# Whole DLRM tower in raw Bass: embedding gathers, pairwise bilinear interaction with split float32r products, and the three-layer MLP on five hand-synchronised engines

A Trainium2 kernel in raw Bass, reviewed for correctness before it was run.

## The reference

~~~python
import numpy as np
import jax
import jax.numpy as jnp
def _softmax(x, axis=-1):
    return jax.nn.softmax(x, axis=axis)
def _gelu(x):
    return jax.nn.gelu(x, approximate=True)
def _silu(x):
    return jax.nn.silu(x)
def _sigmoid(x):
    return jax.nn.sigmoid(x)
def _layernorm(x, axis=-1, eps=1e-05):
    m = jnp.mean(x, axis=axis, keepdims=True)
    v = jnp.var(x, axis=axis, keepdims=True)
    return (x - m) / jnp.sqrt(v + eps)
def _scatter_add(tgt, idx, src, axis=0):
    return tgt.at[idx].add(src)
def _segment_sum(src, seg, n):
    return jax.ops.segment_sum(src, seg, n)
kernel_name = 'mk_dlrm_tower_d1_rec_r8_cc7332'
def setup_inputs(seed: int=0):
    np.random.seed(seed)
    _w = jnp.asarray
    def _rec_inputs():
        import jax
        import jax.numpy as jnp
        _tk = jax.random.key(seed)
        dense_ctx = jax.random.normal(jax.random.fold_in(_tk, 190), (512, 16), jnp.float32)
        ids = jnp.stack([jax.random.randint(jax.random.fold_in(_tk, 200 + f), (512,), 0, v, jnp.int32) for f, v in enumerate([125000, 1000, 12500, 1000, 1250, 12500, 12500, 1000, 12500, 125000, 1250, 1250, 12500, 1250, 1000, 1000, 1250, 125000, 12500, 1000, 1000, 1250, 1250, 12500, 12500, 1250, 1000, 1000, 1000, 1000, 1250, 1000])], axis=1)
        tbl_0 = 0.05 * jax.random.normal(jax.random.fold_in(_tk, 500 + 0), (125000, 64), jnp.float32)
        tbl_1 = 0.05 * jax.random.normal(jax.random.fold_in(_tk, 500 + 1), (1000, 64), jnp.float32)
        tbl_2 = 0.05 * jax.random.normal(jax.random.fold_in(_tk, 500 + 2), (12500, 64), jnp.float32)
        tbl_3 = 0.05 * jax.random.normal(jax.random.fold_in(_tk, 500 + 3), (1000, 64), jnp.float32)
        tbl_4 = 0.05 * jax.random.normal(jax.random.fold_in(_tk, 500 + 4), (1250, 64), jnp.float32)
        tbl_5 = 0.05 * jax.random.normal(jax.random.fold_in(_tk, 500 + 5), (12500, 64), jnp.float32)
        tbl_6 = 0.05 * jax.random.normal(jax.random.fold_in(_tk, 500 + 6), (12500, 64), jnp.float32)
        tbl_7 = 0.05 * jax.random.normal(jax.random.fold_in(_tk, 500 + 7), (1000, 64), jnp.float32)
        tbl_8 = 0.05 * jax.random.normal(jax.random.fold_in(_tk, 500 + 8), (12500, 64), jnp.float32)
        tbl_9 = 0.05 * jax.random.normal(jax.random.fold_in(_tk, 500 + 9), (125000, 64), jnp.float32)
        tbl_10 = 0.05 * jax.random.normal(jax.random.fold_in(_tk, 500 + 10), (1250, 64), jnp.float32)
        tbl_11 = 0.05 * jax.random.normal(jax.random.fold_in(_tk, 500 + 11), (1250, 64), jnp.float32)
        tbl_12 = 0.05 * jax.random.normal(jax.random.fold_in(_tk, 500 + 12), (12500, 64), jnp.float32)
        tbl_13 = 0.05 * jax.random.normal(jax.random.fold_in(_tk, 500 + 13), (1250, 64), jnp.float32)
        tbl_14 = 0.05 * jax.random.normal(jax.random.fold_in(_tk, 500 + 14), (1000, 64), jnp.float32)
        tbl_15 = 0.05 * jax.random.normal(jax.random.fold_in(_tk, 500 + 15), (1000, 64), jnp.float32)
        tbl_16 = 0.05 * jax.random.normal(jax.random.fold_in(_tk, 500 + 16), (1250, 64), jnp.float32)
        tbl_17 = 0.05 * jax.random.normal(jax.random.fold_in(_tk, 500 + 17), (125000, 64), jnp.float32)
        tbl_18 = 0.05 * jax.random.normal(jax.random.fold_in(_tk, 500 + 18), (12500, 64), jnp.float32)
        tbl_19 = 0.05 * jax.random.normal(jax.random.fold_in(_tk, 500 + 19), (1000, 64), jnp.float32)
        tbl_20 = 0.05 * jax.random.normal(jax.random.fold_in(_tk, 500 + 20), (1000, 64), jnp.float32)
        tbl_21 = 0.05 * jax.random.normal(jax.random.fold_in(_tk, 500 + 21), (1250, 64), jnp.float32)
        tbl_22 = 0.05 * jax.random.normal(jax.random.fold_in(_tk, 500 + 22), (1250, 64), jnp.float32)
        tbl_23 = 0.05 * jax.random.normal(jax.random.fold_in(_tk, 500 + 23), (12500, 64), jnp.float32)
        tbl_24 = 0.05 * jax.random.normal(jax.random.fold_in(_tk, 500 + 24), (12500, 64), jnp.float32)
        tbl_25 = 0.05 * jax.random.normal(jax.random.fold_in(_tk, 500 + 25), (1250, 64), jnp.float32)
        tbl_26 = 0.05 * jax.random.normal(jax.random.fold_in(_tk, 500 + 26), (1000, 64), jnp.float32)
        tbl_27 = 0.05 * jax.random.normal(jax.random.fold_in(_tk, 500 + 27), (1000, 64), jnp.float32)
        tbl_28 = 0.05 * jax.random.normal(jax.random.fold_in(_tk, 500 + 28), (1000, 64), jnp.float32)
        tbl_29 = 0.05 * jax.random.normal(jax.random.fold_in(_tk, 500 + 29), (1000, 64), jnp.float32)
        tbl_30 = 0.05 * jax.random.normal(jax.random.fold_in(_tk, 500 + 30), (1250, 64), jnp.float32)
        tbl_31 = 0.05 * jax.random.normal(jax.random.fold_in(_tk, 500 + 31), (1000, 64), jnp.float32)
        _rk = jax.random.fold_in(_tk, 7)
        W_top1 = 0.0441942 * jax.random.normal(jax.random.fold_in(_tk, 801), (512, 512), jnp.float32)
        W_top2 = 0.0441942 * jax.random.normal(jax.random.fold_in(_tk, 802), (512, 256), jnp.float32)
        W_top3 = 0.0625 * jax.random.normal(jax.random.fold_in(_tk, 803), (256, 1), jnp.float32)
        b_top1 = jnp.zeros((512,), jnp.float32)
        b_top2 = jnp.zeros((256,), jnp.float32)
        return (dense_ctx, ids, tbl_0, tbl_1, tbl_2, tbl_3, tbl_4, tbl_5, tbl_6, tbl_7, tbl_8, tbl_9, tbl_10, tbl_11, tbl_12, tbl_13, tbl_14, tbl_15, tbl_16, tbl_17, tbl_18, tbl_19, tbl_20, tbl_21, tbl_22, tbl_23, tbl_24, tbl_25, tbl_26, tbl_27, tbl_28, tbl_29, tbl_30, tbl_31, W_top1, b_top1, W_top2, b_top2, W_top3)
    dense_ctx, ids, tbl_0, tbl_1, tbl_2, tbl_3, tbl_4, tbl_5, tbl_6, tbl_7, tbl_8, tbl_9, tbl_10, tbl_11, tbl_12, tbl_13, tbl_14, tbl_15, tbl_16, tbl_17, tbl_18, tbl_19, tbl_20, tbl_21, tbl_22, tbl_23, tbl_24, tbl_25, tbl_26, tbl_27, tbl_28, tbl_29, tbl_30, tbl_31, W_top1, b_top1, W_top2, b_top2, W_top3 = _rec_inputs()
    def _L0_rec_setup():
        import jax, jax.numpy as jnp
        import numpy as np
        FIELDS = 32
        EMBED = 64
        BATCH = 1024
        PAIR = FIELDS * (FIELDS - 1) // 2
        def _pair_ids(fields):
            pairs = np.array([(i, j) for i in range(fields - 1) for j in range(i + 1, fields)], dtype=np.int32)
            return (jnp.asarray(pairs[:, 0]), jnp.asarray(pairs[:, 1]))
        key = jax.random.key(seed)
        k1, k2 = jax.random.split(key)
        inputs = jax.random.normal(k1, (BATCH, FIELDS, EMBED), dtype=jnp.float32)
        w = 0.05 * jax.random.normal(k2, (PAIR, EMBED, EMBED), dtype=jnp.float32)
        return {'inputs': inputs, 'w': w}
    _L0_rec_all = _L0_rec_setup()
    _L0_rec_in = {k: v for k, v in _L0_rec_all.items() if k in ('w',)}
    del _L0_rec_all
    return {'dense_ctx': dense_ctx, 'ids': ids, 'tbl_0': tbl_0, 'tbl_1': tbl_1, 'tbl_2': tbl_2, 'tbl_3': tbl_3, 'tbl_4': tbl_4, 'tbl_5': tbl_5, 'tbl_6': tbl_6, 'tbl_7': tbl_7, 'tbl_8': tbl_8, 'tbl_9': tbl_9, 'tbl_10': tbl_10, 'tbl_11': tbl_11, 'tbl_12': tbl_12, 'tbl_13': tbl_13, 'tbl_14': tbl_14, 'tbl_15': tbl_15, 'tbl_16': tbl_16, 'tbl_17': tbl_17, 'tbl_18': tbl_18, 'tbl_19': tbl_19, 'tbl_20': tbl_20, 'tbl_21': tbl_21, 'tbl_22': tbl_22, 'tbl_23': tbl_23, 'tbl_24': tbl_24, 'tbl_25': tbl_25, 'tbl_26': tbl_26, 'tbl_27': tbl_27, 'tbl_28': tbl_28, 'tbl_29': tbl_29, 'tbl_30': tbl_30, 'tbl_31': tbl_31, 'W_top1': W_top1, 'b_top1': b_top1, 'W_top2': W_top2, 'b_top2': b_top2, 'W_top3': W_top3, 'L0_rec_w': _L0_rec_in['w']}
def reference(dense_ctx, ids, tbl_0, tbl_1, tbl_2, tbl_3, tbl_4, tbl_5, tbl_6, tbl_7, tbl_8, tbl_9, tbl_10, tbl_11, tbl_12, tbl_13, tbl_14, tbl_15, tbl_16, tbl_17, tbl_18, tbl_19, tbl_20, tbl_21, tbl_22, tbl_23, tbl_24, tbl_25, tbl_26, tbl_27, tbl_28, tbl_29, tbl_30, tbl_31, W_top1, b_top1, W_top2, b_top2, W_top3, L0_rec_w):
    import jax
    import jax.numpy as jnp
    def _L0_rec_ref(inputs, w):
        import jax, jax.numpy as jnp
        import numpy as np
        FIELDS = 32
        EMBED = 64
        BATCH = 1024
        PAIR = FIELDS * (FIELDS - 1) // 2
        def _pair_ids(fields):
            pairs = np.array([(i, j) for i in range(fields - 1) for j in range(i + 1, fields)], dtype=np.int32)
            return (jnp.asarray(pairs[:, 0]), jnp.asarray(pairs[:, 1]))
        ids_x, ids_y = _pair_ids(FIELDS)
        p = inputs[:, ids_x, :]
        q = inputs[:, ids_y, :]
        pw = jnp.einsum('bpi,pij->bpj', p, w)
        out = jnp.einsum('bpj,bpj->bp', pw, q)
        return out
    e = jnp.stack([tbl_0[ids[:, 0]], tbl_1[ids[:, 1]], tbl_2[ids[:, 2]], tbl_3[ids[:, 3]], tbl_4[ids[:, 4]], tbl_5[ids[:, 5]], tbl_6[ids[:, 6]], tbl_7[ids[:, 7]], tbl_8[ids[:, 8]], tbl_9[ids[:, 9]], tbl_10[ids[:, 10]], tbl_11[ids[:, 11]], tbl_12[ids[:, 12]], tbl_13[ids[:, 13]], tbl_14[ids[:, 14]], tbl_15[ids[:, 15]], tbl_16[ids[:, 16]], tbl_17[ids[:, 17]], tbl_18[ids[:, 18]], tbl_19[ids[:, 19]], tbl_20[ids[:, 20]], tbl_21[ids[:, 21]], tbl_22[ids[:, 22]], tbl_23[ids[:, 23]], tbl_24[ids[:, 24]], tbl_25[ids[:, 25]], tbl_26[ids[:, 26]], tbl_27[ids[:, 27]], tbl_28[ids[:, 28]], tbl_29[ids[:, 29]], tbl_30[ids[:, 30]], tbl_31[ids[:, 31]]], axis=1)
    z = _L0_rec_ref(e, L0_rec_w)
    z = z.reshape(z.shape[0], -1)
    h = jnp.concatenate([z, dense_ctx], axis=1)
    h = jnp.maximum(h @ W_top1 + b_top1, 0.0)
    h = jnp.maximum(h @ W_top2 + b_top2, 0.0)
    y = h @ W_top3
    return y
_drawn_inputs = setup_inputs
def setup_inputs(seed=0):
    import zlib
    import numpy as np
    out = dict(_drawn_inputs(seed))
    spreads = {'b_top1': (0.0, 0.1), 'b_top2': (0.0, 0.1)}
    factors = {'tbl_0': 6.385,
     'tbl_1': 6.276,
     'tbl_2': 6.088,
     'tbl_3': 6.251,
     'tbl_4': 4.962,
     'tbl_5': 6.122,
     'tbl_6': 5.944,
     'tbl_7': 5.289,
     'tbl_8': 5.962,
     'tbl_9': 5.735,
     'tbl_10': 6.242,
     'tbl_11': 5.129,
     'tbl_12': 5.207,
     'tbl_13': 5.271,
     'tbl_14': 5.662,
     'tbl_15': 5.547,
     'tbl_16': 5.424,
     'tbl_17': 6.175,
     'tbl_18': 5.146,
     'tbl_19': 5.368,
     'tbl_20': 5.792,
     'tbl_21': 5.583,
     'tbl_22': 5.76,
     'tbl_23': 6.19,
     'tbl_24': 6.027,
     'tbl_25': 5.515,
     'tbl_26': 5.587,
     'tbl_27': 6.062,
     'tbl_28': 5.813,
     'tbl_29': 5.884,
     'tbl_30': 5.893,
     'tbl_31': 5.97}
    for name, (base, spread) in spreads.items():
        noise = np.random.default_rng([zlib.crc32(name.encode()), seed]).standard_normal(out[name].shape)
        drawn = base * np.exp(spread * noise) if base else spread * noise
        out[name] = jnp.asarray(drawn.astype(out[name].dtype))
    for name, factor in factors.items():
        out[name] = (out[name] * factor).astype(out[name].dtype)
    return out
~~~

## The kernel

A first version; none has passed the check yet.

The kernel gathers 32 embeddings per sample and transposes them on the tensor engine. It forms every bilinear pair product as a matmul whose 128 contraction rows stack the high and low parts of w, run once against the high part of e_x and once against the low part, so that float32r keeps near-fp32 accuracy. The vector engine multiplies by the partner embeddings, and a sliding 0/1 selector matmul packs the sums into z rows, with the dense features in the sixteen spare rows. The MLP then runs in fp32, and all engines overlap through counted semaphores over rings for weights, embeddings and products.

~~~python
from contextlib import ExitStack
import numpy as np
import concourse.bass as bass
from concourse import mybir
F32 = mybir.dt.float32
F32R = mybir.dt.float32r
I32 = mybir.dt.int32
U32 = mybir.dt.uint32
ALU = mybir.AluOpType
ACT = mybir.ActivationFunctionType
P = 128
FIELDS = 32
EMB = 64
BATCH = 512
BCH = BATCH // P
DENSE = 16
H1, H2 = 512, 256
N1, N2 = H1 // P, H2 // P
BLOCKS = []
for _x in range(1, FIELDS):
    _ms = list(range((_x + 1) // 2))
    if len(BLOCKS) % 2:
        _last = BLOCKS[-1][1]
        _ms.remove(_last)
        _ms.insert(0, _last)
    BLOCKS += [(_x, _m) for _m in _ms]
NB = len(BLOCKS)
QUADS = NB // 4
ZCH = QUADS // 16
CH = 16
WCH = NB // CH
WCOLS = CH * P
QUADS_PER_W = CH // 4
assert NB == 256 and ZCH * P == FIELDS * (FIELDS - 1) // 2 + DENSE
FIRST = {x: min(n for n, b in enumerate(BLOCKS) if b[0] == x) // 4 for x in range(1, FIELDS)}
LAST = {x: max(n for n, b in enumerate(BLOCKS) if b[0] == x) // 4 for x in range(1, FIELDS)}
def half(n):
    x, m = BLOCKS[n]
    return 2 * m + 1 == x
def z_row(n, r):
    q, c = divmod(n, 4)
    return (q // 16) * P + 32 * c + 2 * (q % 16) + r
ER = 12
XR = 4
RAWR = 3
WSR = 6
AHEAD = 2
L_AHEAD = 2
L_DVE = 10
PREP = {0: -1}
for _x in range(1, FIELDS):
    PREP[_x] = max(-1, FIRST[_x] - AHEAD, LAST.get(_x - XR, -1), PREP[_x - 1])
    assert PREP[_x] < FIRST[_x]
PREPS = {q: [x for x in range(FIELDS) if PREP[x] == q] for q in range(-1, QUADS)}
def dlrm_tower(nc, tables, ids, w, dense, w1, b1, w2, b2, w3, ident, out):
    with ExitStack() as ctx:
        def sb(name, shape, dt=F32):
            return ctx.enter_context(nc.sbuf_tensor(name, shape, dt))
        def ps(name, shape):
            return ctx.enter_context(nc.psum_tensor(name, shape, F32))
        def sem(name):
            return ctx.enter_context(nc.semaphore(name))
        idx = sb("idx", [P, BCH, FIELDS], I32)
        identity = sb("identity", [P, P])
        emb = sb("emb", [P, ER, BCH, 2, EMB])
        eT = sb("eT", [P, FIELDS // 2, BATCH])
        xh = sb("xh", [P, XR, BATCH], F32R)
        xl = sb("xl", [P, XR, BATCH], F32R)
        raw = sb("raw", [P, RAWR, WCOLS])
        ws = sb("ws", [P, WSR, WCOLS], F32R)
        prod = sb("prod", [P, 2, 4, BATCH])
        select = sb("select", [P, 64])
        zT = sb("zT", [P, ZCH, BATCH])
        denseT = sb("denseT", [P, ZCH, BATCH])
        w1s = sb("w1s", [P, ZCH, H1])
        w2s = sb("w2s", [P, N1, H2])
        w3s = sb("w3s", [P, N2])
        b1s = sb("b1s", [P, N1])
        b2s = sb("b2s", [P, N2])
        h1 = prod[:, QUADS % 2, :, :]
        h2 = sb("h2", [P, N2, BATCH])
        y = sb("y", [1, BATCH])
        pu = ps("pu", [P, 4, BATCH])
        pt = ps("pt", [P, 2, BATCH])
        pz = ps("pz", [P, 2, BATCH])
        s_idx = sem("idx_in")
        s_ident = sem("identity_in")
        s_emb = [sem(f"emb_in{x}") for x in range(FIELDS)]
        s_raw = [sem(f"raw_in{i}") for i in range(RAWR)]
        s_mlp = sem("mlp_in")
        zeroed = sem("select_zeroed")
        selected = sem("select_ready")
        wh_ready = sem("w_high_ready")
        wl_dve = sem("w_low_by_vector")
        wl_pool = sem("w_low_by_gpsimd")
        e_twice = sem("e_twice")
        xt_ready = sem("transposed")
        xh_ready = sem("x_high_ready")
        et_ready = sem("eT_ready")
        xl_ready = sem("x_low_ready")
        u_ready = sem("u_ready")
        mult_done = sem("mult_done")
        sum_done = sem("sum_done")
        z_out = sem("z_in_sbuf")
        h1_ready = sem("h1_ready")
        h1_act = sem("h1_by_scalar")
        h1_dve = sem("h1_by_vector")
        h2_ready = sem("h2_ready")
        h2_act = sem("h2_by_scalar")
        h2_dve = sem("h2_by_vector")
        y_ready = sem("y_ready")
        y_out = sem("y_in_sbuf")
        stored = sem("stored")
        block = ctx.enter_context(nc.Block())
        def wl_wait(eng, k):
            if k < L_DVE:
                eng.wait_ge(wl_dve, k + 1)
            else:
                eng.wait_ge(wl_pool, k + 1 - L_DVE)
        @block.sync
        def _(sp):
            sp.dma_start(idx[:], ids).then_inc(s_idx, 16)
            sp.dma_start(identity[:], ident).then_inc(s_ident, 16)
            for k in range(WCH):
                if k >= RAWR:
                    sp.wait_ge(wh_ready, k - RAWR + 1)
                    wl_wait(sp, k - RAWR)
                for h in range(2):
                    sp.dma_start(raw[EMB * h:EMB * (h + 1), k % RAWR, :],
                                 w[:, k * WCOLS:(k + 1) * WCOLS]).then_inc(s_raw[k % RAWR], 16)
                if k == 5:
                    sp.dma_start(denseT[:], dense).then_inc(s_mlp, 16)
                    sp.dma_start(w1s[:], w1).then_inc(s_mlp, 16)
                    sp.dma_start(w2s[:], w2).then_inc(s_mlp, 16)
                    sp.dma_start(w3s[:], w3).then_inc(s_mlp, 16)
                    sp.dma_start(b1s[:], b1).then_inc(s_mlp, 16)
                    sp.dma_start(b2s[:], b2).then_inc(s_mlp, 16)
            sp.wait_ge(y_out, 1)
            sp.dma_start(out, y[:]).then_inc(stored, 16)
            sp.wait_ge(stored, 16)
        def low_part(eng, k, a, b):
            high = ws[EMB:P, k % WSR, a:b]
            return eng.tensor_tensor(high, raw[EMB:P, k % RAWR, a:b], high.bitcast(F32), ALU.subtract)
        @block.gpsimd
        def _(pool):
            pool.wait_ge(s_idx, 16)
            for x in range(FIELDS):
                if x >= ER:
                    pool.wait_ge(xt_ready, x - ER + 1)
                for c in range(BCH):
                    nc.gpsimd.indirect_dma_start(
                        out=emb[:, x % ER, c, 0, :], out_offset=None, in_=tables[x],
                        in_offset=bass.IndirectOffsetOnAxis(ap=idx[:, c, x:x + 1].bitcast(U32), axis=0),
                    ).then_inc(s_emb[x], 16)
            for x in range(FIELDS):
                pool.wait_ge(s_emb[x], 16 * BCH)
            for k in range(L_DVE, WCH):
                pool.wait_ge(wh_ready, k + 1)
                low_part(nc.gpsimd, k, 0, WCOLS).then_inc(wl_pool, 1)
        @block.scalar
        def _(act):
            def split_w(k):
                act.wait_ge(s_raw[k % RAWR], 32 * (k // RAWR + 1))
                if k >= WSR:
                    act.wait_ge(u_ready, 2 * QUADS_PER_W * (k - WSR + 1))
                nc.scalar.copy(ws[:, k % WSR, :], raw[:, k % RAWR, :]).then_inc(wh_ready, 1)
            def twice(x):
                act.wait_ge(s_emb[x], 16 * BCH)
                nc.scalar.copy(emb[:, x % ER, :, 1, :], emb[:, x % ER, :, 0, :]).then_inc(e_twice, 1)
            def prepare(x):
                act.wait_ge(xt_ready, x + 1)
                if x > 0:
                    if x > XR:
                        act.wait_ge(u_ready, 2 * (LAST[x - XR] + 1))
                    nc.scalar.copy(xh[:, x % XR, :], pt[:, x % 2, :]).then_inc(xh_ready, 1)
                h = slice(EMB * (x % 2), EMB * (x % 2) + EMB)
                nc.scalar.copy(eT[h, x // 2, :], pt[h, x % 2, :]).then_inc(et_ready, 1)
            done = 0
            for q in range(-1, QUADS):
                while done < WCH and QUADS_PER_W * (done - L_AHEAD - 1) <= q:
                    split_w(done)
                    done += 1
                for x in PREPS[q]:
                    if x == 0:
                        twice(0)
                    if x + 1 < FIELDS:
                        twice(x + 1)
                    prepare(x)
            act.wait_ge(s_mlp, 6 * 16)
            for n in range(0, N1, 2):
                act.wait_ge(h1_ready, n + 1)
                nc.scalar.activation(h1[:, n, :], pu[:, n, :], ACT.Relu, bias=b1s[:, n:n + 1]).then_inc(h1_act, 1)
            for n in range(0, N2, 2):
                act.wait_ge(h2_ready, n + 1)
                nc.scalar.activation(h2[:, n, :], pt[:, n, :], ACT.Relu, bias=b2s[:, n:n + 1]).then_inc(h2_act, 1)
            act.wait_ge(y_ready, 1)
            nc.scalar.copy(y[:], pz[0:1, 0, :]).then_inc(y_out, 1)
        @block.vector
        def _(dve):
            nc.vector.memset(select[:], 0.0).then_inc(zeroed, 1)
            dve.wait_ge(zeroed, 1)
            nc.vector.memset(select[0:EMB, 30:31], 1.0).then_inc(selected, 1)
            nc.vector.memset(select[EMB:P, 31:32], 1.0).then_inc(selected, 1)
            def split_w(k, part, parts):
                dve.wait_ge(wh_ready, k + 1)
                n = WCOLS // parts
                i = low_part(nc.vector, k, part * n, (part + 1) * n)
                if part == parts - 1:
                    i.then_inc(wl_dve, 1)
            def prepare(x):
                dve.wait_ge(xh_ready, x)
                dve.wait_ge(et_ready, x + 1)
                nc.vector.tensor_tensor(xl[:, x % XR, :], pt[:, x % 2, :], xh[:, x % XR, :].bitcast(F32),
                                        ALU.subtract).then_inc(xl_ready, 1)
            def multiply(n):
                q, a = n // 4, n % 4
                (xa, ma), (xb, mb) = BLOCKS[n], BLOCKS[n + 1]
                dve.wait_ge(u_ready, n // 2 + 1)
                dve.wait_ge(et_ready, xb + 1)
                if q >= 2:
                    dve.wait_ge(sum_done, q - 1)
                if ma == mb:
                    e = eT[:, ma:ma + 1, :].broadcast_to([P, 2, BATCH])
                else:
                    assert mb == ma + 1 or xa == xb
                    e = eT[:, ma:mb + 1:mb - ma, :]
                nc.vector.tensor_tensor(prod[:, q % 2, a:a + 2, :], pu[:, a:a + 2, :], e,
                                        ALU.mult).then_inc(mult_done, 1)
            def z_rows(c):
                if c == 0:
                    dve.wait_ge(s_mlp, 6 * 16)
                dve.wait_ge(sum_done, 16 * (c + 1))
                nc.vector.tensor_tensor(zT[:, c, :], pz[:, c % 2, :], denseT[:, c, :],
                                        ALU.add).then_inc(z_out, 1)
            for k in range(L_AHEAD):
                split_w(k, 0, 1)
            for x in PREPS[-1]:
                if x > 0:
                    prepare(x)
            for q in range(QUADS):
                multiply(4 * q)
                multiply(4 * q + 2)
                for x in PREPS[q]:
                    prepare(x)
                k = q // QUADS_PER_W + L_AHEAD
                if k < L_DVE:
                    split_w(k, q % QUADS_PER_W, QUADS_PER_W)
                if q >= 17 and (q - 17) % 16 == 0:
                    z_rows((q - 17) // 16)
            z_rows(ZCH - 1)
            for n in range(1, N1, 2):
                dve.wait_ge(h1_ready, n + 1)
                nc.vector.tensor_scalar(h1[:, n, :], pu[:, n, :], b1s[:, n:n + 1], 0.0, ALU.add,
                                        ALU.max).then_inc(h1_dve, 1)
            for n in range(1, N2, 2):
                dve.wait_ge(h2_ready, n + 1)
                nc.vector.tensor_scalar(h2[:, n, :], pt[:, n, :], b2s[:, n:n + 1], 0.0, ALU.add,
                                        ALU.max).then_inc(h2_dve, 1)
        @block.tensor
        def _(pe):
            def transpose(x):
                pe.wait_ge(e_twice, x + 1)
                if x >= 2:
                    pe.wait_ge(et_ready, x - 1)
                if x >= 3:
                    pe.wait_ge(xl_ready, x - 2)
                for c in range(BCH):
                    i = nc.tensor.transpose(pt[:, x % 2, c * P:(c + 1) * P],
                                            emb[:, x % ER, c, :, :].rearrange("p t i -> p (t i)"), identity[:])
                i.then_inc(xt_ready, 1)
            def products(q):
                if q % QUADS_PER_W == 0:
                    pe.wait_ge(wh_ready, q // QUADS_PER_W + 1)
                    wl_wait(pe, q // QUADS_PER_W)
                for n in range(4 * q, 4 * q + 4):
                    x, _ = BLOCKS[n]
                    if n % 2 == 0 and q >= 1:
                        pe.wait_ge(mult_done, n // 2 - 1)
                    if n == 0 or BLOCKS[n - 1][0] != x:
                        pe.wait_ge(xh_ready, x)
                        pe.wait_ge(xl_ready, x)
                    k, at = n // CH, n % CH * P
                    weights = ws[:, k % WSR, at:at + P]
                    nc.tensor.matmul(pu[:, n % 4, :], weights, xh[:, x % XR, :], start=True, stop=False)
                    i = nc.tensor.matmul(pu[:, n % 4, :], weights, xl[:, x % XR, :], start=False, stop=True)
                    if n % 2:
                        i.then_inc(u_ready, 1)
            def sums(q):
                c, s = divmod(q, 16)
                pe.wait_ge(mult_done, 2 * q + 2)
                if s == 0 and c >= 2:
                    pe.wait_ge(z_out, c - 1)
                for a in range(4):
                    k = EMB if half(4 * q + a) else P
                    i = nc.tensor.matmul(pz[32 * a:32 * a + 32, c % 2, :], select[0:k, 30 - 2 * s:62 - 2 * s],
                                         prod[0:k, q % 2, a, :], start=(s == 0), stop=(s == 15))
                i.then_inc(sum_done, 1)
            pe.wait_ge(s_ident, 16)
            pe.wait_ge(selected, 2)
            for x in PREPS[-1]:
                transpose(x)
            for q in range(QUADS):
                products(q)
                for x in PREPS[q]:
                    transpose(x)
                if q >= 1:
                    sums(q - 1)
            sums(QUADS - 1)
            pe.wait_ge(s_mlp, 6 * 16)
            pe.wait_ge(z_out, ZCH)
            for n in range(N1):
                for c in range(ZCH):
                    i = nc.tensor.matmul(pu[:, n, :], w1s[:, c, n * P:(n + 1) * P], zT[:, c, :],
                                         start=(c == 0), stop=(c == ZCH - 1))
                i.then_inc(h1_ready, 1)
            for n in range(N2):
                for c in range(N1):
                    if n == 0:
                        pe.wait_ge(h1_dve if c % 2 else h1_act, c // 2 + 1)
                    i = nc.tensor.matmul(pt[:, n, :], w2s[:, c, n * P:(n + 1) * P], h1[:, c, :],
                                         start=(c == 0), stop=(c == N1 - 1))
                i.then_inc(h2_ready, 1)
            for c in range(N2):
                pe.wait_ge(h2_dve if c % 2 else h2_act, c // 2 + 1)
                i = nc.tensor.matmul(pz[0:1, 0, :], w3s[:, c:c + 1], h2[:, c, :],
                                     start=(c == 0), stop=(c == N2 - 1))
            i.then_inc(y_ready, 1)
def kernel(**inputs):
    import concourse.bacc as bacc
    from concourse.bass_utils import run_bass_kernel_spmd
    w = np.asarray(inputs["L0_rec_w"])
    pair = {}
    for i in range(FIELDS - 1):
        for j in range(i + 1, FIELDS):
            pair[i, j] = len(pair)
    order = [pair[2 * m + (0 if half(n) else r), x] for n, (x, m) in enumerate(BLOCKS) for r in range(2)]
    w_blocks = np.ascontiguousarray(w[order].transpose(2, 0, 1).reshape(EMB, NB * P))
    rows = np.zeros(ZCH * P, np.int64)
    dense_rows = []
    for n, (x, m) in enumerate(BLOCKS):
        rows[z_row(n, 0)] = pair[2 * m, x]
        if half(n):
            rows[z_row(n, 1)] = len(pair) + len(dense_rows)
            dense_rows.append(z_row(n, 1))
        else:
            rows[z_row(n, 1)] = pair[2 * m + 1, x]
    w1 = np.asarray(inputs["W_top1"])[rows].reshape(ZCH, P, H1).transpose(1, 0, 2)
    dense = np.zeros((ZCH * P, BATCH), np.float32)
    dense[dense_rows] = np.asarray(inputs["dense_ctx"]).T
    dense = dense.reshape(ZCH, P, BATCH).transpose(1, 0, 2)
    arrays = {
        "ids": np.asarray(inputs["ids"]).reshape(BCH, P, FIELDS).transpose(1, 0, 2),
        "w": w_blocks,
        "dense": dense,
        "w1": w1,
        "b1": np.asarray(inputs["b_top1"]).reshape(N1, P).T,
        "w2": np.asarray(inputs["W_top2"]).reshape(N1, P, H2).transpose(1, 0, 2),
        "b2": np.asarray(inputs["b_top2"]).reshape(N2, P).T,
        "w3": np.asarray(inputs["W_top3"]).reshape(N2, P).T,
        "ident": np.eye(P, dtype=np.float32),
    }
    for f in range(FIELDS):
        arrays[f"tbl_{f}"] = np.asarray(inputs[f"tbl_{f}"])
    arrays = {f"in_{k}": np.ascontiguousarray(v) for k, v in arrays.items()}
    nc = bacc.Bacc("TRN2", target_bir_lowering=False, num_devices=1)
    aps = {k[3:]: nc.dram_tensor(k, v.shape, mybir.dt.from_np(v.dtype), kind="ExternalInput").ap()
           for k, v in arrays.items()}
    out = nc.dram_tensor("out_y", (BATCH, 1), F32, kind="ExternalOutput").ap()
    dlrm_tower(nc, [aps[f"tbl_{f}"] for f in range(FIELDS)], aps["ids"], aps["w"], aps["dense"],
               aps["w1"], aps["b1"], aps["w2"], aps["b2"], aps["w3"], aps["ident"],
               out.rearrange("b o -> o b"))
    r = run_bass_kernel_spmd(nc, [arrays], core_ids=[0])
    return r.results[0]["out_y"]
~~~

## The check

The check is the build for the chip, then a run in the instruction-level simulator with its race detector on. The run must end, and the outputs must be finite and agree with the reference within bounds. The ways it can end:

A. it passes
B. a data race: two accesses to the same memory (SBUF, PSUM or DRAM) that nothing orders, a PSUM bank conflict among them
C. a semaphore race: a wait that different increments can meet, or an increment or clear that is not ordered with a wait and can change what the wait sees
D. deadlock or hang: instructions wait on each other for ever, whether the build finds the cycle, the simulator stops, or the run times out
E. NaN or inf turns up in an output or on the way
F. wrong values: finite, but they differ from the reference by more than the check allows
G. a read of memory that was never written or still holds another tile's data, or an access out of bounds
H. the build refuses the kernel: no space, an operand or instruction that the hardware rules do not allow, or a check of the builder such as low-precision accumulation
I. the chip stops the program with an error

## The review, before the run

**PSUM.** `pu`, `pt` and `pz` take 4 + 2 + 2 banks, all eight.
- `pu`: block n reuses the bank of n-4, whose pair index is n/2-2. `pe.wait_ge(mult_done, n // 2 - 1)` covers that. The vector engine reads banks a and a+1 while the PE fills the other two.
- `pt`: `transpose(x)` waits `et_ready >= x-1` and `xl_ready >= x-2`. The vector `prepare` waits `et_ready >= x+1`, so ScalarE and VectorE never read one bank together.
- `pz`: `sums` at c >= 2 waits `z_out >= c-1`, and `z_rows(c)` waits 16(c+1) sums. The four open groups share a bank but sit in different quadrants. The Trainium skill's "PSUM — Partial Sum Buffer" says the start flag clears bits per bank and quadrant, so they do not disturb one another.
- The MLP reuses all three tensors after `z_out >= 4`, which follows every sum and, through `xl_ready >= 31`, every `pt` read.

**SBUF rings.**
- `raw`: SP waits `wh_ready` and `wl_wait` for k-3, covering both readers. The two DMAs of a chunk add 32, and ScalarE waits for the full 32 per trip.
- `ws`: slot k-6 is released at `u_ready >= 8(k-5)`, the end of quad 4k-21. ScalarE asks for this at q = 4k-12.
- `xh`/`xl`: the four slots are released at `2*(LAST[x-4]+1)`. x = 4 takes slot 0, which x = 0 never used. `xl` inherits the order through `xh_ready`.
- `emb`: the gather for x waits `xt_ready >= x-11`. `twice` is ordered behind that gather by `s_emb[x]`.
- `prod`: `sum_done >= q-1` frees slot q-2. `h1` aliases slot 0, last read by `sums(62)`, and is written only after `h1_ready`.
- `select`: the overlapping memsets are separated by the wait on `zeroed`.

**Deadlock.** PREP starts with 0–4 at -1, 5 and 6 at 0, 7 at 1, and ends with 31 at 58. Each is below its FIRST and not below LAST of x-4. VectorE finishes the low part of chunk k at q = 4k-5, and the PE needs it at 4k. Raw chunk k needs low chunk k-3, done at q = 4k-17 while VectorE owns it; ScalarE wants raw chunk k at 4k-12. GpSimd takes chunks 10–15 after all gathers. The last gather needs `xt_ready >= 20`, reached after the transpose at q = 20, while the first GpSimd chunk is needed at q = 40. `z_rows(0)` runs at q = 17, long before `sums(32)` asks for it. No cycle found.

**Semaphores.** Each compute semaphore is incremented by one engine only. `s_mlp` is read only at its total of 96. Each `s_emb[x]` is read only at 64.

**Indices and layout.** There are 256 blocks with 16 halves, so 496 pairs plus 16 dense rows. A pair of blocks straddling two x shares m by the reordering, so the broadcast is right. Half blocks contract only 64 rows, so row r = 1 receives zero and then the dense feature. Selector columns 30 and 31 land on rows 2s and 2s+1, matching `z_row`. The weight columns are (pair, i) with j on partitions, matching the einsum.

**Space and reads.** SBUF use is 199,968 bytes per partition. The skill's "SBUF — State Buffer" gives about 208 KiB usable. Every read region is written first.

**Numerics.** Subtracting the rounded high part before rounding the low part leaves small residuals. The sums and the MLP stay in fp32.

**Least trusted.** The output `pz[32 * a:32 * a + 32, c % 2, :]` at a = 3 starts at partition 96 with no explicit tile position. The skill's "TensorE: Matmul & The Clock Gate" lists 96 as a legal column tile, so this closes unless the builder is stricter. Next are float32r results written by GpSimd, and the three vector low-part pieces covered by one increment on the fourth. The latter holds if the engine completes in order.

Chances: A 63%, B 7%, C 2%, D 4%, E 1%, F 6%, G 2%, H 14%, I 1%.

Forecast: A.

## The result

The version passed the check.

## Why

No earlier try and no run with a part left out is shown, so the single pass and the code carry the explanation. The consequences of slips below are reasoned from the code and were not run.

**`pt`, shared by three engines.** The PE writes it, and ScalarE and VectorE both read it. From x = 3 on, `transpose(x)` reuses a bank only after `pe.wait_ge(et_ready, x - 1)` and `pe.wait_ge(xl_ready, x - 2)`, which cover both readers of field x-2. VectorE's `dve.wait_ge(et_ready, x + 1)` also holds it until ScalarE's second read of the bank has ended. With only `dve.wait_ge(xh_ready, x)`, VectorE's subtraction could overlap ScalarE's eT copy in one bank. That would be a bank conflict although both sides only read.

**`pu`.** `pe.wait_ge(mult_done, n // 2 - 1)` asks for exactly the pair that last used the two banks. For n = 4 it asks for 1, the multiply of banks 0 and 1; for n = 6 it asks for 2. One less would let a matmul overwrite unread products.

**`pz`.** The four open groups sit at partitions 0, 32, 64 and 96 of one bank, each in its own quadrant, so one group's start does not clear another's bits. Chunk c reuses the bank of c-2 after `pe.wait_ge(z_out, c - 1)`. The place of `z_rows` in the VectorE loop matters too, at q = 17, 33 and 49. Suppose all three of those calls stood after the loop. The PE would stop in `sums(32)`, waiting for `z_out` 1, which only `z_rows` gives. VectorE would stop inside the loop, at quad 34, waiting for `u_ready` 69, which `products(34)` gives and the PE issues after `sums(32)`. That closes a cycle. Moving `z_rows(0)` alone would not close one: `z_rows(1)` at q = 33 would raise `z_out` to 1, and `sums(32)` could overwrite chunk 0 before it is read.

**Weights.** ScalarE writes all 128 rows of `ws`, then `low_part` overwrites rows 64 to 127 with the residual. `wh_ready` orders the two, and `wl_wait(pe, ...)` holds the PE until the second is done. Chunk k takes its slot after `u_ready` 8(k-5), the last quad of chunk k-6. In `raw`, SP waits for both readers before it refills a slot. That also keeps `s_raw` clean: ScalarE has passed its wait for the slot's earlier chunk before the next pair of DMAs can add to the count.

**Shared DMA semaphores.** Four gathers share `s_emb[x]` and six loads share `s_mlp`. Both are read only at their totals, 64 and 96, so no partial count can stand for a finished transfer.

**Values.** `twice` puts the same embedding in both row halves. The stacked weights therefore give high and low w times `xh`, and the second matmul adds both times `xl`. Half blocks repeat pair (2m, x) in their upper columns, so the upper product rows are finite. `k = EMB if half(4 * q + a) else P` keeps them out of the sum. With `P` everywhere, the spare z rows would hold a stray bilinear term plus the dense feature, which gives wrong values.

**MLP reuse.** `h1` lies over `prod` slot 0, last read by `sums(62)`. Its writers wait on `h1_ready`, which the PE raises only after `z_out` reaches 4, hence after all 64 sums.

**Not settled.** The evidence does not show how much error margin is left, whether plain float32r would also have passed, or which waits could be dropped. No speed is shown.

## On a chip

The pass leaves open whether float32r rounds on silicon as it does in the simulator, for ScalarE, VectorE and GpSimd as writers alike; nothing shown measures that. It also leaves open whether the one increment on the last of four VectorE low-part pieces covers the other three on silicon. The code relies on in-order completion there; a skill page gives VectorE's queue as strict FIFO, which speaks for it without measuring this case.

## The review in hindsight

The forecast was right. What decided it was counting each ring against the engine that frees it: `ws` released at quad 4k-21 and asked for at 4k-12, the low part done at 4k-5 and needed at 4k, and the last gather freed at q = 20 against the first GpSimd chunk at q = 40. These counts hold when redone, and so does the total of 199,968 bytes.

The place it trusted least, the output at partition 96, was accepted by the build, as the cited column-tile rule allowed.

Two steps were thinner than the rest. "Every read region is written first" names no line, although the upper rows of half blocks needed one: the host's `order` fills them with a repeated pair, and `et_ready` at `xb + 1` covers the upper half of `eT`. The doubt "holds if the engine completes in order" was left hanging, though a skill page gives VectorE's queue as strict FIFO.

## What to carry to other kernels

When two engines read the same PSUM bank, look for a wait between the readers as well as between writer and reader, because simultaneous reads of one bank and quadrant collide too. When several DMAs share one semaphore, check that every wait asks for the full total and that the next DMA on the semaphore cannot start before the DMAs counted in that total are known to have finished. For each ring in a hand-synchronised kernel, write down the trip where a slot is freed and the trip where it is wanted, in each engine's own program order. Groups that accumulate together in one PSUM bank should lie in different 32-partition quadrants; groups that share a quadrant need disjoint columns, with the start flag on only the first matmul issued in that bank and quadrant or, on trn2 only, a memset to 0 first and no start flag on any matmul.
